# A change to a kernel

A Trainium2 kernel in raw Bass. Each change is traced through the code before it is run; then its result is given, and at the end why.

## The inputs

The reference program's inputs, by name, type and shape:

~~~text
L0_attn_x: float32 [4, 512, 128]
L0_attn_W_kv_down: float32 [128, 128]
L0_attn_W_k_up: float32 [128, 128]
L0_attn_W_v_up: float32 [128, 128]
L0_attn_W_q: float32 [128, 128]
L0_attn_W_q_rope: float32 [128, 32]
L0_attn_W_k_rope: float32 [128, 32]
L0_attn_W_o: float32 [128, 128]
L0_ffn_sW1: float32 [1, 128, 512]
L0_ffn_sb1: float32 [1, 512]
L0_ffn_sW2: float32 [1, 512, 128]
L0_ffn_sb2: float32 [1, 128]
L0_ffn_rW1: float32 [15, 128, 256]
L0_ffn_rb1: float32 [15, 256]
L0_ffn_rW2: float32 [15, 256, 128]
L0_ffn_rb2: float32 [15, 128]
L0_ffn_gW: float32 [128, 15]
L0_ffn_gb: float32 [15]
L0_c: float32 [4, 128]
L0_wmod: float32 [128, 768]
L1_attn_w_qkv: float32 [8, 16, 48]
L1_attn_w_proj: float32 [8, 16, 16]
L1_attn_b_proj: float32 [128]
L1_ffn_Wr: float32 [128, 8]
L1_ffn_br: float32 [8]
L1_ffn_ln_g: float32 [128]
L1_ffn_ln_b: float32 [128]
L1_ffn_W1: float32 [8, 128, 512]
L1_ffn_b1: float32 [8, 512]
L1_ffn_W2: float32 [8, 512, 128]
L1_ffn_b2: float32 [8, 128]
L1_c: float32 [4, 128]
L1_wmod: float32 [128, 768]
~~~

## The kernel

This version passes the check below. Parts that the changes do not touch are left out, as marked.

~~~python
from contextlib import ExitStack
import concourse.bass as bass
import numpy as np
from concourse import mybir
F32 = mybir.dt.float32
F32R = mybir.dt.float32r
BF16 = mybir.dt.bfloat16
I32 = mybir.dt.int32
ALU = mybir.AluOpType
ACT = mybir.ActivationFunctionType
AX = mybir.AxisListType
P = 128
NB, T, D = 4, 512, 128
# ... lines 14 to 17 left out
E0, E1 = 15, 8
TOP = 3
CPR = 2 * E0 + 4
# ... lines 21 to 42 left out
BLK = 256
CAP = T * NB // BLK
SPARSE = NB - 1
CAP0 = T * SPARSE // BLK
# ... lines 47 to 52 stand in the diff
    p = np.arange(P)
    c[:, C_ID:C_ID + P] = np.eye(P)
# ... lines 55 to 76 left out
class Signal:
    def __init__(self, sem, keys):
        self.sem, self.keys, self.left = sem, list(keys), set(keys)
        self.value = {key: n + 1 for n, key in enumerate(self.keys)}
        assert len(self.value) == len(self.keys)
    def by(self, ins, key):
        self.left.remove(key)
        ins.then_inc(self.sem, 1)
        return ins
    def wait_ge(self, eng, key):
        eng.wait_ge(self.sem, self.value[key])
        if eng.engine == mybir.EngineType.SP:
            eng.nop(nofuse=True)
class Steps:
    def __init__(self, eng, sem):
        self.eng, self.sem, self.n = eng, sem, 0
    def step(self, ins):
        ins.then_inc(self.sem, 1)
        self.n += 1
        self.eng.wait_ge(self.sem, self.n)
# ... lines 97 to 99 left out
    at = {q: [] for q in range(-1, NQ)}
    for G in range(4 * NG):
        spread = (((-5, (0, 1, 2)), (-4, (3, 4, 5)), (-3, (6, 7))), ((-6, (0, 1)), (-5, (2, 3)), (-4, (4, 5)), (-3, (6, 7))))[L]
        for q, ns in spread:
# ... lines 104 to 119 left out
LAST0 = {(0, "d"): ["T.ot3"], (1, "d"): ["T.on"], (2, "b"): ["mt1"], (2, "d"): ["T.proj"], (3, "b"): ["T.ns"], (3, "d"): ["T.na"],
         (4, "b"): ["T.n1", "T.n2"], (4, "d"): ["T.n3"], (5, "b"): ["ot0", "T.ne"], (6, "b"): ["mt2"], (6, "d"): ["T.ln2"], (7, "b"): ["T.hin"],
         (7, "d"): ["T.lg", "T.ht"], (8, "b"): ["T.ex"], (8, "d"): ["T.rt1"], (9, "b"): ["ot1", "T.rt2"], (10, "b"): ["mt3"], (10, "d"): ["T.rk", "bt"],
         (11, "d"): ["T.gt"], (13, "b"): ["ot2"]}
LEAD = [["P.ns", "P.na", "P.n1", "P.n2", "P.n3", "P.ne", "P.ln1", "P.rp", "P.q", "P.rs", "P.k", "P.v"], []]
# ... lines 125 to 138 stand in the diff
         "T.ex", "T.m2", "T.m3", "T.rt1", "T.rt2", "T.rk", "T.he"]
MISC = ["ot0", "ot1", "ot2", "ot3", "on", "proj", "ln2", "lg", "gt", "rk", "mt0", "mt1", "mt2", "mt3",
        "ln1", "rp", "rs", "q", "k", "v", "xy0", "xy1", "xy2", "xy3", "tb0", "tb1", "tb2", "tb3", "tb4", "wo0", "wo1", "ht"]
def named(entry, a, to):
    kind, _, name = entry.rpartition(".")
# ... lines 144 to 146 left out
def beside_quad(a, q, place):
    entries = (LAST0 if a == NB - 1 else TABLE[a // NB]).get((q, place), [])
    first = [("wo0", 0)] if (a, q, place) == (0, 1, "d") else [("c2", NB - 1)] if (a, q, place) == (NB, 11, "d") else []
    lo = a // NB * NB
# ... lines 151 to 176 left out
def build(nc, a, out):
    ctx = ExitStack()
    with ctx:
        def sem(name):
            return ctx.enter_context(nc.semaphore(name))
        def sig(name, keys):
            return Signal(sem(name), keys)
        cursor = [16512]
        def put(name, shape, dt=F32, at=None):
            size = int(np.prod(shape[1:])) * (2 if dt == BF16 else 4)
            if at is None:
                at, cursor[0] = cursor[0], cursor[0] + (size + 63) // 64 * 64
            return nc.alloc_sbuf_tensor_at(name, shape, dt, offset=at)
        def room(size):
            at, cursor[0] = cursor[0], cursor[0] + size
            return at
        KB = 1024
# ... lines 194 to 220 left out
        gateT = put("gateT", [P, T])
# ... lines 222 to 234 left out
        top = put("top", [P, NT, 8])
# ... lines 236 to 241 left out
        base0 = put("base0", [P, E0])
        idx0 = put("idx0", [P, SPARSE, NT, TOP], I32)
# ... lines 244 to 269 left out
        wst = [put("wst0", [P, 4, T], at=at_ring), put("wst1", [P, 4, T], at=at_ring + 8 * KB), put("wst2", [P, 4, T], at=wst_at)]
# ... lines 271 to 276 stand in the diff
        stage1 = put("stage1", [P, 2, 8, P], at=at_h + 8 * KB)
        blk = put("blk", [P, 6, 16, E1], at=at_h + 8 * KB)
        blkn = put("blkn", [P, 4, 16], at=at_h + 11 * KB)
        xt = put("xt", [P, BLK], at=at_h + 12 * KB)
# ... lines 281 to 311 left out
        p_o = ctx.enter_context(nc.psum_tensor("p_o", [P, T], F32))
        p_m = ctx.enter_context(nc.psum_tensor("p_m", [P, T], F32))
        xs0 = nc.dram_tensor("xs0", (STORE * BLK, D), F32).ap()
# ... lines 315 to 321 left out
        cut = sig("cut", [(Q, half) for Q in range(NQ) for half in range(2)])
# ... lines 323 to 325 left out
        full, taken = sig("misc_full", misc), sig("misc_taken", misc)
        before = dict(zip(misc[1:], misc))
# ... lines 328 to 333 left out
        gate_ready = sig("gate_ready", order_of("gt"))
# ... lines 335 to 337 left out
        routed = [v for v in units if UNIT[v][1] < E0]
        spread, gated = sig("spread", routed), sig("gated", routed)
        g_hi, g_lo, y_step = sig("g_hi", units), sig("g_lo", units), sig("y_step", units)
        y_evac = sig("y_evac", list(range(NB)))
        rope_set = sig("rope_set", [G for G in range(4 * NG) if G % NG < 3])
        htok_ready = sig("htok_ready", list(range(NB, STAGES)))
# ... lines 344 to 349 stand in the diff
        xt0_full, xh0_ready, xl0_ready, w0_here = (sig(n, blocks0) for n in ("xt0_full", "xh0_ready", "xl0_ready", "w0_here"))
# ... lines 351 to 357 stand in the diff
        w_here = sig("w_here", blocks)
        e_full, relu_done, e_hi, e_lo = (sig(n, blocks) for n in ("e_full", "relu_done", "e_hi", "e_lo"))
        y_full, yt_ready, z_full, yb_ready = (sig(n, blocks) for n in ("y_full", "yt_ready", "z_full", "yb_ready"))
        xb_in, yb_out = [sem(f"xb_in{i}") for i in range(NBLK)], [sem(f"yb_out{i}") for i in range(2)]
        row_done = sig("row_done", list(range(NB)))
        loads = [sem(f"load{i}") for i in range(9)]
        n_load = [0] * 9
        pool_set = sem("pool_set")
        cols_full, cols_ready, exp_c, silu_ready = (sem(n) for n in ("cols_full", "cols_ready", "exp_c", "silu_ready"))
        mod_full, mod_ready = sem("mod_full"), sem("mod_ready")
        kvd_full, kvd_ready, abs_full, abs_ready = (sem(n) for n in ("kvd_full", "kvd_ready", "abs_full", "abs_ready"))
        dve_set, rope_k = sem("dve_set"), sem("rope_k")
        dve_step, pool_step = sem("dve_step"), sem("pool_step")
        PIECE0 = [(which, lo, min(lo + 8, hi)) for which in range(2) for first, hi in ((0, 2 * E0), (2 * E0, CPR)) for lo in range(first, hi, 8)]
        PIECE1 = [(which, e) for which in range(2) for e in range(0, E1, 2)]
        staged0 = [sem(f"staged0_{k}") for k in range(4)]
        staged1 = [sem(f"staged1_{k}") for k in range(2)]
        split0, split1 = sig("split0", list(range(len(PIECE0)))), sig("split1", list(range(len(PIECE1))))
        head_rows = [sem(f"head_rows{s}") for s in range(3)]
        head_rows1 = [sem(f"head_rows1_{g}") for g in range(NG)]
        rope_rows = sem("rope_rows")
        m_rows = sem("m_rows")
        zeroed, scattered, stored = (sem(n) for n in ("zeroed", "scattered", "stored"))
        gathered = [sem(f"gathered{r}") for r in range(NB)]
        k_ones, k_zero = sem("k_ones"), sem("k_zero")
# ... lines 383 to 385 left out
        def apart(eng):
            eng.nop(nofuse=True)
# ... lines 388 to 396 left out
        in_units = {part for v in range(DSTEPS) for part in beside_unit(v)} | {part for n in range(NBLK0 + 3) for part in beside_block(n)}
        last_p_m = [part for part in misc if part[1] < NB and part not in in_units][-1]
# ... lines 399 to 405 stand in the diff
        def by_head(ap):
# ... lines 407 to 410 left out
        def _(sp):
# ... lines 412 to 432 left out
            def expert0(n):
                which, lo, hi = PIECE0[n]
                if n >= 4:
                    split0.wait_ge(sp, n - 4)
# ... lines 437 to 459 left out
            def rope_dma(r):
                taken.wait_ge(sp, ("rs", r))
# ... lines 462 to 469 left out
            def head_dma(G, which=(0, 1)):
# ... lines 471 to 473 left out
                elif G == 0 and 1 in which:
                    sp.wait_ge(pool_set, 5)
                    apart(sp)
                for w in which:
                    part = ("q", "k")[w]
                    taken.wait_ge(sp, (part, r))
# ... lines 480 to 482 left out
            def head1_dma(G):
# ... lines 484 to 487 left out
                taken.wait_ge(sp, ("q", NB + r))
# ... lines 489 to 491 left out
                taken.wait_ge(sp, ("k", NB + r))
# ... lines 493 to 500 left out
            def m_dma(L, G):
                taken.wait_ge(sp, (f"mt{G % NG}", NB * L + G // NG))
# ... lines 503 to 527 left out
            def second_layer(lo, hi):
                n_g, gi, go = a["L1_attn_w_qkv"].shape
# ... lines 530 to 541 stand in the diff
                    rope_dma(r + 1)
                if r == 0:
                    expert0(5)
                m_dma(0, G + 2)
                if r == 0:
# ... lines 547 to 565 stand in the diff
                    xl0_ready.wait_ge(sp, n - SLOTS)
                at = sp.value_load(btab0[0:1, 0, n:n + 1], min_val=0, max_val=STORE - 1)
                sp.dma_start(xb0[:, n % SLOTS, :, :].rearrange("p t d -> p (t d)").unsqueeze(1), blocks0_of[:, bass.ds(at, 1), :]).then_inc(xb0_in[n % SLOTS], 16)
            def block_out(n):
                yb0_ready.wait_ge(sp, n)
                at = sp.value_load(btab0[0:1, 0, n:n + 1], min_val=0, max_val=STORE - 1)
                sp.dma_start(blocks0_of[:, bass.ds(at, 1), :], yb0[:, n % 2, :, :].rearrange("p t d -> p (t d)").unsqueeze(1)).then_inc(yb0_out[n % 2], 16)
            exp_done.wait_ge(sp, (0, 16 * (4 * NG - 3) + 15))
            table0_ready.wait_ge(sp, 0)
            sp.wait_ge(scattered0, 16 * TOP * NT * SPARSE)
# ... lines 576 to 584 left out
            for n in range(10):
                sp.dma_start(xs[2048 * n:2048 * (n + 1), :].rearrange("(p b) d -> p b d", p=P),
                             hl1[:, 3:4, 0:D].broadcast_to([P, 16, D])).then_inc(zeroed, 16)
# ... lines 588 to 604 left out
            for n in range(NBLK):
                where.append(sp.value_load(btab[0:1, 0, n:n + 1], min_val=0, max_val=E1 * CAP + NBLK))
                sp.dma_start(xb[:, n, :, :].rearrange("p t d -> p (t d)").unsqueeze(1), blocks_of[:, bass.ds(where[n], 1), :]).then_inc(xb_in[n], 16)
            for n in range(NBLK):
                yb_ready.wait_ge(sp, n)
                sp.dma_start(blocks_of[:, bass.ds(where[n], 1), :], yb[:, n % 2, :, :].rearrange("p t d -> p (t d)").unsqueeze(1)).then_inc(yb_out[n % 2], 16)
# ... lines 611 to 613 left out
            sp.wait_ge(stored, 16 * NB)
        @block.gpsimd
# ... lines 616 to 622 stand in the diff
            pool.wait_ge(loads[3], n_load[3])
            half = DR // 2
            pool.tensor_copy(by_dim(rhs_abs[:, 0:P]), by_head(raw[:, 2 * P:3 * P]))
            pool.tensor_copy(rhs_abs[:, 2 * P + DR:2 * P + DR + half], rhs_abs[:, 2 * P + half:2 * P + DR])
            pool.tensor_copy(rhs_abs[:, 2 * P + DR + half:2 * P + 2 * DR], rhs_abs[:, 2 * P:2 * P + half]).then_inc(pool_set, 1)
            pool.wait_ge(loads[5], n_load[5])
            pool.tensor_scalar(by_dim(w_q0[:, :]), by_head(raw[:, 0:P]), SCALE0, None, ALU.mult)
            pool.tensor_copy(w_rope[:, DR:DR + half], w_rope[:, half:DR])
            pool.tensor_copy(w_rope[:, DR + half:2 * DR], w_rope[:, 0:half]).then_inc(pool_set, 1)
# ... lines 632 to 637 stand in the diff
            pool.memset(lg[:, :, :], 0.0)
            pool.memset(pr[:, :, :], 0.0)
            pool.memset(gate2[:, :, :], 0.0).then_inc(pool_set, 1)
            pool.wait_ge(pool_set, 4)
            pool.memset(k_op0[96:P, 2 * GH:3 * GH, :], 1.0).then_inc(pool_set, 1)
            pool.wait_ge(pool_set, 5)
# ... lines 644 to 654 left out
            def weights0(n, step):
                which, lo, hi = PIECE0[n]
# ... lines 657 to 666 left out
            def weights1(n):
# ... lines 668 to 670 left out
                hi, lo = (w1[:, which, part, e:e + 2, :, :].rearrange("p e c n -> p e (c n)") for part in range(2))
                steps.step(pool.tensor_copy(r32(hi), src))
                split1.by(pool.tensor_tensor(r32(lo), src, hi, ALU.subtract), n)
            def second_weights():
                pool.wait_ge(loads[8], n_load[8])
                pool.tensor_scalar(w_qkv[:, 0:D], w_qkv[:, 0:D], SCALE1, None, ALU.mult)
                pool.wait_ge(cols_ready, 1)
                pool.tensor_copy(b_cols[:, :, 0:4], cols[:, R_B1:R_B1 + C1].rearrange("p (e c) -> p e c", c=4))
                pool.tensor_copy(b_cols[:, :, 4:5], cols[:, R_B2:R_B2 + E1].unsqueeze(2)).then_inc(pool_set, 1)
# ... lines 680 to 684 left out
                tri = ring[:, at:at + 2, P * kc:P * (kc + 1)]
                cut.by(pool.affine_select(tri, tri, [[0, 2], [1, P]], ALU.is_ge, fill, base=0, channel_multiplier=-1), (Q, half))
# ... lines 687 to 694 stand in the diff
            for G in range(3):
                for half in range(2):
                    rope_copy(G, 0, half)
            for r in range(NB):
                for k in range(8 * NG):
                    cut_half(4 * NG * r + k // 2, k % 2)
                    if k < 4 and r:
                        rope_copy(4 * r + 2, k // 2, k % 2)
                    elif 16 <= k < 20 and r < NB - 1:
# ... lines 704 to 714 stand in the diff
                        scatter0(r - 2, k)
                    elif r == 3 and k >= 22:
# ... lines 717 to 721 left out
            table0_ready.wait_ge(pool, 0)
            split0.wait_ge(pool, len(PIECE0) - 1)
# ... lines 724 to 726 left out
            for n in range(NBLK0):
                e = pool.value_load(btab0[0:1, 1, n:n + 1], min_val=0, max_val=E0 - 1)
                if n >= 4:
                    y0_full.wait_ge(pool, n - 4)
# ... lines 731 to 736 stand in the diff
                    pool.memset(gate3[:, :], 0.0).then_inc(gate3_clear, 1)
            def gather0(r):
                for k in range(TOP):
                    for t in range(NT):
                        pool.indirect_dma_start(yg0[r][:, k, t, :], None, xs0,
                                                bass.IndirectOffsetOnAxis(ap=idx0[:, r, t, k:k + 1], axis=0)).then_inc(gathered0[r], 16)
            y0_full.wait_ge(pool, NBLK0 - 1)
            yt0_ready.wait_ge(pool, NBLK0 - 1)
            for i in range(2):
                pool.wait_ge(yb0_out[i], 16 * ((NBLK0 + 1 - i) // 2))
# ... lines 747 to 751 left out
            pool.tensor_scalar(hl1[:, 7, :], hl1[:, 3, :], cst[:, C_HM:C_HM + 1], None, ALU.add).then_inc(k_ones, 1)
            pool.wait_ge(k_ones, 1)
            added0.wait_ge(pool, 0)
# ... lines 755 to 759 left out
            def add_bias(s):
                xn_ready.wait_ge(pool, ("P.ne", s))
                taken.wait_ge(pool, ("tb3", NB - 1))
# ... lines 763 to 765 left out
            def modulate(s):
                xn_ready.wait_ge(pool, ("T.ne", s))
                if s > NB:
                    xn3_ready.wait_ge(pool, ("he", s - 1))
                else:
                    added0.wait_ge(pool, SPARSE - 1)
# ... lines 772 to 775 left out
            def scatter(s):
# ... lines 777 to 779 left out
                taken.wait_ge(pool, ("rk", s))
# ... lines 781 to 813 left out
        def _(act):
# ... lines 815 to 817 left out
            act.activation(kvdT[:, :], singles[0][:, 0:P], ACT.Copy).then_inc(kvd_ready, 1)
# ... lines 819 to 832 stand in the diff
                L, r = s // NB, s % NB
                key = (name, s)
                src = bank(key)
                if name in ("on", "ln1", "ln2", "q", "k", "rs", "v", "gt", "ht", "mt0", "mt1", "mt2", "mt3", "tb0", "tb1", "tb2", "tb3", "tb4"):
# ... lines 837 to 862 left out
                elif name == "rs":
# ... lines 864 to 867 left out
                    if s == 0:
                        taken.wait_ge(act, key)
# ... lines 870 to 877 left out
                elif name == "v":
                    if s == 0:
                        act.wait_ge(pool_set, 4)
                    if s >= 2:
                        pv_done.wait_ge(act, ((s - 2) // NB, NG * NT * ((s - 2) % NB + 1) - 1))
                    apart(act)
# ... lines 884 to 890 stand in the diff
                        apart(act)
                    take(key, act.activation(r32((gateT, gate3)[r == 3][32 * r:32 * r + 32, :]), src[0:32, :], ACT.Copy))
                elif name == "ex":
                    logits_ready.wait_ge(act, ("lg", s))
                    E = (E0, E1)[L]
                    rt_exp.by(act.activation(pr[:, :, 0:E], lg[:, :, 0:E], ACT.Exp), key)
# ... lines 897 to 902 stand in the diff
                    apart(act)
                    h_hi_ready.by(act.activation(r32(h[:, r, 0, :]), hF[:, :], ACT.Copy), key)
                elif name == "ht":
                    split0.wait_ge(act, len(PIECE0) - 1)
                    if s:
                        act.wait_ge(scattered0, 16 * TOP * NT * s)
                    apart(act)
                    take(key, act.activation(h_tok0[:, :, :].rearrange("p t d -> p (t d)"), src[:, :], ACT.Copy))
                elif name == "tb4":
                    y0_full.wait_ge(act, NBLK0 - 1)
# ... lines 913 to 948 left out
            def routed_rows():
                def rounded_rows(n):
                    xt0_full.wait_ge(act, n)
                    if n >= 2:
                        e0_full.wait_ge(act, n - 2)
                    apart(act)
                    xh0_ready.by(act.activation(r32(xt0_hi[:, n % 2, :]), singles[1][:, 0:BLK], ACT.Copy), n)
                def hidden(n):
                    e0_full.wait_ge(act, n)
                    w0_here.wait_ge(act, n)
                    if n >= 3:
                        e0_lo.wait_ge(act, n - 3)
# ... lines 961 to 979 left out
            def dense():
                for v in range(DSTEPS):
# ... lines 982 to 993 left out
                    if 1 <= v <= len(units):
# ... lines 995 to 1001 left out
                        else:
                            y0_full.wait_ge(act, NBLK0 - 1)
# ... lines 1004 to 1055 left out
            for L in range(2):
                for name, b in lead_parts(L):
                    part(name, b)
                if L == 0:
                    act.wait_ge(rope_rows, R_ROWS)
                    apart(act)
                    for G in range(3):
# ... lines 1063 to 1069 stand in the diff
                for s in range(NB * L, NB * L + NB):
                    attention(s)
# ... lines 1072 to 1079 left out
        def _(pe):
# ... lines 1081 to 1083 left out
            pe.transpose(p_m[:, 0:R_N], rows[:, :], cst[0:R_N, C_ID:C_ID + R_N]).then_inc(cols_full, 1)
# ... lines 1085 to 1087 left out
            pe.wait_ge(pool_set, 2)
# ... lines 1089 to 1101 left out
            def part(name, s):
# ... lines 1103 to 1107 left out
                if key in before:
                    taken.wait_ge(pe, before[key])
# ... lines 1110 to 1116 left out
                elif name in ("ln1", "ln2"):
                    xn_ready.wait_ge(pe, (("P.ne", "T.ne")[name == "ln2"], s))
# ... lines 1119 to 1126 left out
                elif name == "gt":
                    gate_ready.wait_ge(pe, key)
                    for t in range(NT):
                        ins = pe.transpose(dst[0:32, P * t:P * (t + 1)], gate2[:, t, :], ident)
                elif name == "rk":
                    E = (E0, E1)[L]
# ... lines 1133 to 1176 left out
            def max_unit(L, m):
# ... lines 1178 to 1193 left out
                hi = T if L else max(2 * P, P * (qt + 1))
# ... lines 1195 to 1263 left out
            def routed_rows():
# ... lines 1265 to 1273 left out
                def first_layer(n):
# ... lines 1275 to 1280 left out
                    for c in range(2):
                        dst = pairs[n % 2][:, 0, BLK * c:BLK * (c + 1)]
                        hi, lo = (r32(wst0[n % 4][:, half, P * c:P * (c + 1)]) for half in range(2))
# ... lines 1284 to 1287 left out
                def second_layer(n):
                    e0_lo.wait_ge(pe, n)
                    if n >= 2:
                        yt0_ready.wait_ge(pe, n - 2)
                    elif n == 0:
                        oT_ready.wait_ge(pe, (0, 4 * NG - 1))
                    else:
                        taken.wait_ge(pe, last_p_m)
                    dst = (p_o, p_m)[n % 2][:, 0:BLK]
                    for c in range(2):
                        hi, lo = (r32(wst0[n % 4][:, 2 + half, P * c:P * (c + 1)]) for half in range(2))
                        pe.matmul(dst, hi, r32(hid0_hi[:, n % 3, c, :]), start=(c == 0), stop=False)
                        pe.matmul(dst, hi, r32(hid0_lo[:, n % 3, c, :]), start=False, stop=False)
                        ins = pe.matmul(dst, lo, r32(hid0_hi[:, n % 3, c, :]), start=False, stop=(c == 1))
                    y0_full.by(ins, n)
                def rows_out(n):
                    yt0_ready.wait_ge(pe, n)
# ... lines 1305 to 1322 left out
            def dense():
                def hidden(v):
# ... lines 1325 to 1329 left out
                    else:
                        gelu0_done.wait_ge(pe, NBLK0 - 1)
                        yb0_ready.wait_ge(pe, NBLK0 - 1)
                    for c in range(2):
                        hi, lo = (r32(w0[:, 0, half, 2 * u + c, :]) for half in range(2))
# ... lines 1335 to 1338 left out
                def spread_gate(v):
                    e = UNIT[v][1]
                    if e == 0:
# ... lines 1342 to 1359 stand in the diff
                        pe.matmul(dst[:, :], r32(id_r[:, :]), r32(h[:, r, 1, :]), start=False, stop=False)
                    g_lo.wait_ge(pe, v)
                    for c in range(2):
                        hi, lo = (r32(w0[:, 1, half, 2 * u + c, :]) for half in range(2))
# ... lines 1364 to 1367 left out
                split0.wait_ge(pe, len(PIECE0) - 1)
# ... lines 1369 to 1377 left out
            def expert_blocks():
# ... lines 1379 to 1388 left out
                def first_layer(n):
# ... lines 1390 to 1395 left out
                    for c in range(4):
                        dst = pairs[n % 2][:, c // 2, BLK * (c % 2):BLK * (c % 2) + BLK]
                        hi, lo = (r32(wst[n % 3][:, half, P * c:P * (c + 1)]) for half in range(2))
# ... lines 1399 to 1402 left out
                def second_layer(n):
                    e_lo.wait_ge(pe, n)
                    if n >= 2:
                        yt_ready.wait_ge(pe, n - 2)
                    dst = (p_o, p_m)[n % 2][:, 0:BLK]
                    for c in range(4):
                        hi, lo = (r32(wst[n % 3][:, 2 + half, P * c:P * (c + 1)]) for half in range(2))
                        pe.matmul(dst, hi, r32(hid1_hi[:, n % 2, c, :]), start=(c == 0), stop=False)
                        pe.matmul(dst, hi, r32(hid1_lo[:, n % 2, c, :]), start=False, stop=False)
                        ins = pe.matmul(dst, lo, r32(hid1_hi[:, n % 2, c, :]), start=False, stop=(c == 3))
                    y_full.by(ins, n)
# ... lines 1414 to 1445 left out
        def _(dve):
# ... lines 1447 to 1479 left out
            def modulation(L):
                dve.wait_ge(mod_full, L + 1)
                step(dve.tensor_copy(modT[:, L, :, :].rearrange("p j b -> p (j b)"), p_o[:, 6 * NB * L:6 * NB * (L + 1)]))
                if L == 0:
                    dve.tensor_scalar(modT[:, 0, 1, :], modT[:, 0, 1, :], 1.0, None, ALU.add).then_inc(mod_ready, 1)
# ... lines 1485 to 1493 left out
                dve.tensor_scalar(modT[:, :, 4, :], modT[:, :, 4, :], 1.0, None, ALU.add).then_inc(mod_ready, 1)
            def take(key, ins):
                taken.by(ins, key)
            def part(name, s):
# ... lines 1498 to 1500 left out
                E, k = (E0, E1)[L], (TOP, 1)[L]
# ... lines 1502 to 1508 left out
                if name[:2] in ("P.", "T."):
                    kind, what = name[0], name[2:]
                    if what == "ns":
                        if kind == "T":
                            taken.wait_ge(dve, ("proj", s))
                        elif s == 0:
                            dve.wait_ge(loads[1], n_load[1])
                        elif s < NB:
                            dve.wait_ge(loads[4], n_load[4])
                        norm_stats(kind, x[:, r, :, :])
                    elif what == "na":
                        norm_seed(kind)
                    elif what == "ne":
                        if kind == "T" and s < STAGES - 1 and ("ln1", s + 2) in full.value and (s + 2) // NB == L:
                            full.wait_ge(dve, ("ln1", s + 2))
# ... lines 1524 to 1560 left out
                elif name in ("q", "k"):
                    hi_ready.wait_ge(dve, key)
                    n = 2 * (name == "k")
                    hi, lo = (hl1[:, 2 * n, :], hl1[:, LOW1[name], :]) if L else (hl[:, n, :], hl[:, n + 1, :])
# ... lines 1565 to 1575 left out
                elif name == "lg":
                    take(key, dve.tensor_tensor(lgv, src[:, 0:16 * NT].rearrange("p (t e) -> p t e", t=NT)[:, :, 0:E],
                                                b_rt[L][:, :].unsqueeze(1).broadcast_to([P, NT, E]), ALU.add))
                    taken.wait_ge(dve, key)
# ... lines 1580 to 1590 left out
                elif name == "rt2":
# ... lines 1592 to 1598 left out
                    if L == 0:
                        if s:
                            full.wait_ge(dve, ("gt", s - 1))
# ... lines 1602 to 1605 left out
                        gate_ready.by(dve.tensor_tensor(r32(gate2[:, :, 16:32]), gate[:, :, :], gate2[:, :, 0:16], ALU.subtract), ("gt", s))
                    if ("rk", s) in full.value:
                        step(dve.tensor_scalar(oh[:, :, 0:E], pr[:, :, left:16], -2.0, None, ALU.is_equal))
                        oh_ready.by(dve.tensor_copy(oh_bf[:, :, 0:E], oh[:, :, 0:E]), ("rk", s))
# ... lines 1610 to 1621 stand in the diff
                    same, full_k = blk0[:, 0:NT * TOP * E].rearrange("p (t k e) -> p t k e", t=NT, k=TOP), [P, NT, TOP, E]
                    step(dve.tensor_tensor(same, rank[:, :, 0:E].unsqueeze(2).broadcast_to(full_k), top[:, :, 0:TOP].unsqueeze(3).broadcast_to(full_k),
# ... lines 1624 to 1649 left out
            def add_experts(r):
                y = yg0[r]
                dve.wait_ge(gathered0[r], 16 * TOP * NT)
                taken.wait_ge(dve, ("tb4", NB - 1))
# ... lines 1654 to 1657 left out
                for k in range(1, TOP):
                    for t in range(NT):
                        ins = dve.scalar_tensor_tensor(out=y[:, 0, t, :], in0=y[:, k, t, :], scalar=gate0[:, r, t, k:k + 1], in1=y[:, 0, t, :],
                                                       op0=ALU.mult, op1=ALU.add)
                    step(ins)
# ... lines 1663 to 1668 stand in the diff
                cnt, nb, cum, first = (blk0[:, lo:lo + E] for lo in (328, 344, 360, 376))
                ex, at_0, which = (blk0[:, lo:lo + N] for lo in (392, 424, 456))
                step(dve.tensor_scalar(first, iota[:, 0:E], float(ROOM0), 1.0, ALU.mult, ALU.add))
# ... lines 1672 to 1687 left out
            def max_unit(L, m):
# ... lines 1689 to 1695 left out
                hi = T if L else P * (qt + 1)
# ... lines 1697 to 1739 left out
            def routed_rows():
                def low_rows(n):
                    xh0_ready.wait_ge(dve, n)
                    if n >= 2:
                        e0_full.wait_ge(dve, n - 2)
                    apart(dve)
                    xl0_ready.by(dve.tensor_tensor(r32(xt0_lo[:, n % 2, :]), singles[1][:, 0:BLK], xt0_hi[:, n % 2, :], ALU.subtract), n)
                def low_hidden(n):
                    e0_hi.wait_ge(dve, n)
                    if n >= 3:
                        y0_full.wait_ge(dve, n - 3)
                    apart(dve)
                    e0_lo.by(dve.tensor_tensor(r32(hid0_lo[:, n % 3, :, :]), hid0[:, n % 3, :, :], hid0_hi[:, n % 3, :, :], ALU.subtract), n)
                def result(n):
                    y0_full.wait_ge(dve, n)
# ... lines 1755 to 1758 left out
                def rows_out(n):
                    z0_full.wait_ge(dve, n)
                    if n >= 2:
                        dve.wait_ge(yb0_out[n % 2], 16 * (n // 2))
                    apart(dve)
# ... lines 1764 to 1773 stand in the diff
                        rows_out(n - 3)
                    for name, b in beside_block(n):
# ... lines 1776 to 1791 left out
            def block_table():
                N = NBLK
                cnt, nb, cum, cmp = (blk[:, i, 0, :] for i in range(4))
                taken.wait_ge(dve, ("rk", STAGES - 1))
# ... lines 1796 to 1813 left out
            def expert_blocks():
# ... lines 1815 to 1822 left out
                def low_hidden(n):
                    e_hi.wait_ge(dve, n)
                    if n >= 2:
                        y_full.wait_ge(dve, n - 2)
                    apart(dve)
                    e_lo.by(dve.tensor_tensor(r32(hid1_lo[:, n % 2, :, :]), hid1[:, n % 2, :, :], hid1_hi[:, n % 2, :, :], ALU.subtract), n)
# ... lines 1829 to 1853 left out
            for r in range(NB):
# ... lines 1855 to 1857 left out
                    ins = dve.scalar_tensor_tensor(out=yg[:, r, t, :], in0=yg[:, r, t, :], scalar=gate1[:, r, t:t + 1], in1=tabs[:, 2, r, :],
                                                   op0=ALU.mult, op1=ALU.mult)
# ... lines 1860 to 1866 stand in the diff
            assert not s.left, s.left
# ... lines 1868 to 1886 left out
~~~

## The check

Each version is built for the chip and then run in the instruction-level simulator with its race detector on. The run must end, and the outputs must be finite and agree with the reference within bounds. A version can fail by a data race, a semaphore race, a deadlock, NaN or inf, wrong values, a read of memory that it has not written, or a refusal by the build. The simulator fills memory that was never written with NaN and refuses most reads of bytes that still belong to an earlier tile.

## Change 1, to the kernel above

~~~diff
--- before.py
+++ after.py
@@ -47,6 +47,7 @@
 ROOM0 = CAP0 * BLK
 NBLK0 = (TOP * T * SPARSE + E0 * (BLK - 1)) // BLK
 STORE = E0 * CAP0 + NBLK0 - TOP * T * SPARSE // BLK
+SPARE = STORE - E0 * CAP0
 SLOTS = 8
 def constants():
     c = np.zeros((P, C_N + 3 * P), np.float32)
@@ -125,14 +126,14 @@
 WEIGHT_STEP = {at: n for n, at in enumerate([(0, k) for k in (*range(6, 16), *range(20, 24), *range(28, 32))]
                                             + [(1, k) for k in range(4, 16)])}
 UNITS = CPR // 2
-UNIT = [(r, u) for r in range(SPARSE) for u in (E0, E0 + 1)] + [(NB - 1, u) for u in range(UNITS)]
+UNIT = [(0, E0), (0, E0 + 1)] + [(NB - 1, u) for u in range(5)] + [(r, u) for r in (1, 2) for u in (E0, E0 + 1)] + [(NB - 1, u) for u in range(5, UNITS)]
 LAST = [max(v for v, (q, u) in enumerate(UNIT) if q == r) for r in range(NB)]
 DEPTH = 3
 DSTEPS = len(UNIT) + DEPTH + 3
 BESIDE0 = {1: ["T.ot3"], 3: ["T.on"], 4: ["T.proj"], 6: ["T.ns"], 7: ["T.na"], 8: ["T.n1"], 9: ["T.n2"], 10: ["T.n3"], 11: ["T.ne"],
            13: ["T.ln2"], 15: ["T.hin"], 16: ["T.lg"], 18: ["T.ex"], 20: ["T.rt1"], 22: ["T.rt2"], 24: ["T.gt"]}
-BESIDE = {1: ["tb4"], 7: ["c0"], 8: ["tb0"], 9: ["P.ns"], 10: ["P.na", "tb1"], 11: ["P.n1", "P.n2"], 12: ["P.n3", "P.ne"], 13: ["P.ln1"], 14: ["tb2"],
-          15: ["P.q"], 16: ["tb3"], 17: ["P.k"], 18: ["wo1"], 19: ["P.v"], DSTEPS - 2: ["c1"]}
+BESIDE = {1: ["tb4"], 8: ["c0"], 9: ["P.ns"], 10: ["P.na"], 11: ["P.n1", "P.n2"], 12: ["P.n3", "P.ne"], 13: ["P.ln1"], 14: ["tb0"],
+          15: ["P.q"], 16: ["P.k"], 17: ["tb1"], 18: ["P.v"], 19: ["tb2"], 20: ["tb3"], 21: ["wo1"], DSTEPS - 2: ["c1"]}
 for _r in range(NB):
     BESIDE.setdefault(LAST[_r] + DEPTH + 1, []).insert(0, f"xy{_r}")
 DRAIN = ["T.ot3", "T.on", "T.proj", "T.ns", "T.na", "T.n1", "T.n2", "T.n3", "T.ne", "T.ln2", "T.hs", "T.lg", "T.ha", "T.m1",
@@ -271,6 +272,7 @@
         at_h = room(16 * KB)
         h = put("h", [P, NB, 2, T], at=at_h)
         stage0 = put("stage0", [P, 4, 8, P], at=at_h)
+        zero0 = put("zero0", [P, T], at=at_h + 8 * KB)
         h_tok0 = put("h_tok0", [P, NT, D], at=at_h + 12 * KB)
         blk0 = put("blk0", [P, T], at=at_h + 14 * KB)
         tabs = put("tabs", [P, 4, NB, D], at=at_h)
@@ -344,6 +346,7 @@
         bias_added = sig("bias_added", list(range(NB, STAGES)))
         xn3_ready = sig("xn3_ready", order_of("he"))
         oh_ready = sig("oh_ready", order_of("rk"))
+        idx_ready = sig("idx_ready", list(range(SPARSE)))
         blocks = list(range(NBLK))
         blocks0 = list(range(NBLK0))
         table0_ready, table_ready = sig("table0_ready", [0]), sig("table_ready", [0])
@@ -351,7 +354,9 @@
         e0_full, gelu0_done, e0_hi, e0_lo = (sig(n, blocks0) for n in ("e0_full", "gelu0_done", "e0_hi", "e0_lo"))
         y0_full, yt0_ready, z0_full, yb0_ready = (sig(n, blocks0) for n in ("y0_full", "yt0_ready", "z0_full", "yb0_ready"))
         xb0_in, yb0_out = [sem(f"xb0_in{i}") for i in range(SLOTS)], [sem(f"yb0_out{i}") for i in range(2)]
-        scattered0, gate3_clear, zeroed0, zeros_set = (sem(n) for n in ("scattered0", "gate3_clear", "zeroed0", "zeros_set"))
+        scattered0, gate3_clear = (sem(n) for n in ("scattered0", "gate3_clear"))
+        CLEARS = [5, 5, 7]
+        zeroed0, zeros_set = [sem(f"zeroed0_{r}") for r in range(SPARSE)], sem("zeros_set")
         gathered0 = [sem(f"gathered0_{r}") for r in range(SPARSE)]
         added0 = sig("added0", list(range(SPARSE)))
         xt_full, xh_ready, xl_ready = (sig(n, blocks) for n in ("xt_full", "xh_ready", "xl_ready"))
@@ -399,7 +404,7 @@
         first_bank = {("rp", 0): singles[0][:, :], ("q", 0): singles[1][:, :], ("rs", 0): pairs[0][:, 0, :], ("k", 0): pairs[1][:, 0, :]}
         def bank(part):
             return first_bank[part] if part in first_bank else singles[0] if part in in_units else p_m
-        acc = [p_o, p_m, p_o, p_m]
+        acc = [p_o, p_o, p_o, p_m]
         M_ROWS, H_ROWS, H_ROWS1, R_ROWS = 32, 16 * 6, 16 * 5, 16 * 6
         TERM = [(0, 0, 1), (0, 1, 0)]
         HIGH1, LOW1 = {"q": slice(0, 2), "k": slice(4, 7, 2)}, {"q": 2, "k": 5}
@@ -530,12 +535,29 @@
                 for g in range(n_g * lo // 2, n_g * hi // 2):
                     load(8, w_qkv[gi * g:gi * (g + 1), go * g:go * (g + 1)], a["L1_attn_w_qkv"][g])
                     load(8, w_out[1][gi * g:gi * (g + 1), gi * g:gi * (g + 1)], a["L1_attn_w_proj"][g])
+            def clear(n):
+                if n < 5 * SPARSE:
+                    part, e = n // 5, 3 * (n % 5)
+                    if n == 5:
+                        sp.wait_ge(zeros_set, 1)
+                        apart(sp)
+                    zeros = zero0 if part else gateT
+                    room = xs0[0:E0 * ROOM0, :].rearrange("(e j p b) d -> p j e (b d)", e=E0, j=SPARSE, p=P)
+                    sp.dma_start(room[:, part, e:e + 3, :], zeros[:, :].unsqueeze(1).broadcast_to([P, 3, T])).then_inc(zeroed0[part], 16)
+                else:
+                    first = (E0 * CAP0 + (n - 5 * SPARSE) * SPARE // 2) * BLK
+                    sp.dma_start(xs0[first:first + SPARE // 2 * BLK, :].rearrange("(p u b) d -> p u (b d)", p=P, b=2),
+                                 zero0[:, 0:2 * D].unsqueeze(1).broadcast_to([P, SPARE // 2, 2 * D])).then_inc(zeroed0[SPARSE - 1], 16)
+            clears = iter(range(sum(CLEARS)))
             for r in range(NB):
                 G = NG * r
                 m_dma(0, G + 1)
                 head_dma(G + 3)
-                if r == 2:
-                    second_layer(0, 1)
+                if r == 0:
+                    sp.wait_ge(pool_set, 4)
+                    apart(sp)
+                for _ in range((1, 1, 1, 3)[r]):
+                    clear(next(clears))
                 if r == 0:
                     expert0(4)
                 if r < NB - 1:
@@ -547,19 +569,27 @@
                     expert0(6)
                 if r < NB - 1:
                     head_dma(G + 4)
+                    for _ in range((1, 1, 2)[r]):
+                        clear(next(clears))
                 m_dma(0, G + 3)
-                if r == 2:
-                    second_layer(1, 2)
                 if r == 0:
                     expert0(7)
                 if r < NB - 1:
                     head_dma(G + 5)
                     if r == 0:
                         expert0(8)
+                    if r < 2:
+                        clear(next(clears))
                     m_dma(0, G + 4)
                     head_dma(G + 6)
+                    for _ in range((1, 2, 2)[r]):
+                        clear(next(clears))
                 if r == 0:
                     expert0(9)
+            for r in range(SPARSE):
+                sp.wait_ge(zeroed0[r], 16 * CLEARS[r])
+            apart(sp)
+            second_layer(0, 2)
             blocks0_of = xs0.rearrange("(b p t) d -> p b (t d)", t=2, p=P)
             def block_in(n):
                 if n >= SLOTS:
@@ -616,7 +646,6 @@
         def _(pool):
             steps = Steps(pool, pool_step)
             pool.memset(w_out[1][:, :], 0.0)
-            pool.memset(gateT[:, :], 0.0).then_inc(zeros_set, 1)
             pool.memset(w_qkv[:, :], 0.0).then_inc(pool_set, 1)
             pool.wait_ge(pool_set, 1)
             steps.step(pool.memset(k_op0[96:P, 0:2 * GH, :], 1.0))
@@ -632,6 +661,7 @@
             pool.wait_ge(pool_set, 3)
             pool.memset(vaug[:, :, :, :, HD:HD + 1], 1.0)
             pool.memset(gate[:, :, :], 1.0)
+            pool.memset(gateT[:, :], 0.0)
             pool.memset(pw[:, :, :], -1.0)
             for L in range(2):
                 pool.memset(topk[L][:, :, :], -1.0)
@@ -687,8 +717,8 @@
             def scatter0(s, i):
                 if i == 0:
                     taken.wait_ge(pool, ("ht", s))
-                    taken.wait_ge(pool, ("rk", s))
-                    pool.wait_ge(zeroed0, 16 * (STORE // 8))
+                    idx_ready.wait_ge(pool, s)
+                    pool.wait_ge(zeroed0[s], 16 * CLEARS[s])
                     apart(pool)
                 t, k = i // TOP, i % TOP
                 pool.indirect_dma_start(xs0, bass.IndirectOffsetOnAxis(ap=idx0[:, s, t, k:k + 1], axis=0), h_tok0[:, t, :], None).then_inc(scattered0, 16)
@@ -704,11 +734,13 @@
                         rope_copy(4 * r + 4, k // 2 % 2, k % 2)
                     elif 24 <= k < 28 and r < NB - 1:
                         rope_copy(4 * r + 5, k // 2 % 2, k % 2)
+                    elif (r, k) == (1, 17):
+                        split0.wait_ge(pool, len(PIECE0) - 1)
+                        apart(pool)
+                        pool.memset(zero0[:, :], 0.0).then_inc(zeros_set, 1)
                     elif (r, k) in WEIGHT_STEP:
                         n = WEIGHT_STEP[r, k]
                         weights0(n // 3, n % 3)
-                    elif (r, k) == (3, 12):
-                        second_weights()
                     if r in (1, 2) and k >= 28:
                         scatter0(r - 1, k - 28)
                     elif r in (2, 3) and 4 <= k < 12:
@@ -731,6 +763,8 @@
                     apart(pool)
                 pool.tensor_copy(b_blk0[:, n % 4, :].unsqueeze(1), b0_of[:, bass.ds(e, 1), :])
                 w0_here.by(pool.tensor_copy(r32(wst0[n % 4][:, :, :].unsqueeze(2)), w0_of[:, :, bass.ds(e, 1), :]), n)
+                if n == 20:
+                    second_weights()
                 if n == 12:
                     full.wait_ge(pool, ("proj", NB - 1))
                     apart(pool)
@@ -819,14 +853,6 @@
             act.wait_ge(abs_full, 1)
             act.activation(w_abs[:, :], singles[1][:, 0:256], ACT.Copy)
             act.activation(w_rope[:, 2 * DR:4 * DR], singles[1][:, 256:320], ACT.Copy).then_inc(abs_ready, 1)
-            def clear(lo, hi):
-                act.wait_ge(zeros_set, 1)
-                apart(act)
-                for n in range(lo, hi):
-                    first = 8 * BLK * n
-                    act.dma_start(xs0[first:first + 8 * BLK, :].rearrange("(p a b) d -> p a (b d)", p=P, b=4),
-                                  gateT[:, :].unsqueeze(1).broadcast_to([P, 4, T])).then_inc(zeroed0, 16)
-            clear(0, 4)
             def take(part, ins):
                 taken.by(ins, part)
             def part(name, s):
@@ -884,7 +910,7 @@
                     take(key, act.activation(vaug[:, s % 2, :, :, 0:HD], src[:, :].rearrange("p (t h d) -> p t h d", t=NT, d=HD), ACT.Copy))
                 elif name == "gt":
                     if r == 0:
-                        act.wait_ge(zeroed0, 16 * (STORE // 8))
+                        act.wait_ge(zeroed0[0], 16 * CLEARS[0])
                         apart(act)
                     if r == 3:
                         act.wait_ge(gate3_clear, 1)
@@ -897,6 +923,9 @@
                 elif name == "hin":
                     taken.wait_ge(act, ("ln2", s))
                     split0.wait_ge(act, len(PIECE0) - 1)
+                    if r == 2:
+                        act.wait_ge(zeroed0[1], 16 * CLEARS[1])
+                        act.wait_ge(zeroed0[2], 16 * CLEARS[2])
                     if r == 3:
                         act.wait_ge(scattered0, 16 * TOP * NT * SPARSE)
                         table0_ready.wait_ge(act, 0)
@@ -1063,7 +1092,6 @@
                         for at in (GH * G, GH * G + 2):
                             ins = act.activation(r32(k_op0[0:96, at:at + 2, :]), qk_rope[:, 1:2, :].broadcast_to([96, 2, T]), ACT.Copy)
                         ins.then_inc(rope_k, 1)
-                    clear(4, STORE // 8)
                 part("mt0", NB * L)
                 if L == 0:
                     act.wait_ge(mod_full, 2)
@@ -1342,18 +1370,17 @@
                         taken.wait_ge(pe, ("gt", NB - 1))
                         xl0_ready.wait_ge(pe, NBLK0 - 1)
                     else:
-                        gated.wait_ge(pe, v - 1)
+                        gated.wait_ge(pe, routed[routed.index(v) - 1])
                     spread.by(pe.matmul(singles[1][:, :], r32(sel[:, e:e + 1].broadcast_to([P, P])), r32(gate3[:, :]), start=True, stop=True), v)
                 def second(v):
                     r, u = UNIT[v]
                     dst = acc[r]
                     if u == (0 if r == NB - 1 else E0):
-                        if r < 2:
+                        taken.wait_ge(pe, ("gt", r))
+                        if r in (0, NB - 1):
                             yt0_ready.wait_ge(pe, NBLK0 - 1)
-                            taken.wait_ge(pe, ("gt", r))
                         else:
-                            y_evac.wait_ge(pe, r - 2)
-                            taken.wait_ge(pe, ("gt", r))
+                            y_evac.wait_ge(pe, r - 1)
                         at = slice(32 * r, 32 * r + 32)
                         pe.matmul(dst[:, :], b_2[at, :], (gateT, gate3)[r == 3][at, :], start=True, stop=False)
                         pe.matmul(dst[:, :], r32(id_r[:, :]), r32(h[:, r, 0, :]), start=False, stop=False)
@@ -1610,12 +1637,12 @@
                 elif name == "rk" and L == 0:
                     step(dve.tensor_tensor(rank[:, :, 0:E], src[:, 0:16 * NT].rearrange("p (t e) -> p t e", t=NT)[:, :, 0:E],
                                            base0[:, :].unsqueeze(1).broadcast_to([P, NT, E]), ALU.add))
+                    take(key, dve.tensor_tensor(base0[:, :], base0[:, :], src[:, 64:64 + E], ALU.add))
                     step(dve.tensor_tensor(rank[:, :, 0:E], rank[:, :, 0:E], oh[:, :, 0:E], ALU.mult))
-                    step(dve.tensor_tensor(base0[:, :], base0[:, :], src[:, 64:64 + E], ALU.add))
                     for t in range(NT):
                         ins = dve.max(top[:, t, :], rank[:, t, 0:E])
                     step(ins)
-                    take(key, dve.tensor_scalar(idx0[:, r, :, :], top[:, :, 0:TOP], -1.0, None, ALU.add))
+                    idx_ready.by(dve.tensor_scalar(idx0[:, r, :, :], top[:, :, 0:TOP], -1.0, None, ALU.add), r)
                     if s == 0:
                         split0.wait_ge(dve, len(PIECE0) - 1)
                         apart(dve)
@@ -1663,6 +1690,7 @@
                 step(dve.tensor_tensor(y[:, 0, :, :], y[:, 0, :, :], tab0[:, r:r + 1, :].broadcast_to([P, NT, D]), ALU.mult))
                 added0.by(dve.tensor_tensor(x_row(r), x_row(r), y[:, 0, :, :].rearrange("p t d -> p (t d)"), ALU.add), r)
             def block_table0():
+                taken.wait_ge(dve, ("rk", SPARSE - 1))
                 N, E, iota = NBLK0, E0, cst[:, C_IOTA:C_IOTA + 32]
                 at, full_n = hT[:, 0:N * E].rearrange("p (n e) -> p n e", n=N), [P, N, E]
                 over, until = (blk0[:, lo:lo + E * n].rearrange("p (a b) -> p a b", a=E) for lo, n in ((0, CAP0), (96, E)))
@@ -1764,10 +1792,10 @@
                     yb0_ready.by(dve.tensor_copy(yb0[:, n % 2, :, :].rearrange("p t d -> p (t d)"), pairs[0][:, 1, 0:BLK]), n)
                 low_rows(0)
                 for n in range(NBLK0 + 3):
+                    if 1 <= n <= NBLK0:
+                        low_hidden(n - 1)
                     if n + 1 < NBLK0:
                         low_rows(n + 1)
-                    if n < NBLK0:
-                        low_hidden(n)
                     if 2 <= n <= NBLK0 + 1:
                         result(n - 2)
                     if n >= 3:
@@ -1860,7 +1888,7 @@
                 step(ins)
                 row_done.by(dve.tensor_tensor(x_row(r), x_row(r), yg[:, r, :, :].rearrange("p t d -> p (t d)"), ALU.add), r)
         for s in (s_full, s_taken, st_full, exp_done, pv_done, oT_ready, m_hi, full, taken, hi_ready, xn_ready, logits_ready, rt_exp,
-                  gate_ready, table0_ready, xt0_full, xh0_ready, xl0_ready, w0_here, e0_full, gelu0_done, e0_hi, e0_lo, y0_full, yt0_ready,
+                  gate_ready, table0_ready, idx_ready, xt0_full, xh0_ready, xl0_ready, w0_here, e0_full, gelu0_done, e0_hi, e0_lo, y0_full, yt0_ready,
                   z0_full, yb0_ready, added0, h_hi_ready, h_lo_ready, hid_full, gelu_done, spread, gated, g_hi, g_lo, y_step, y_evac, rope_set, htok_ready,
                   bias_added, xn3_ready, oh_ready, split0, split1, xt_full, xh_ready, xl_ready, w_here, e_full, relu_done, e_hi, e_lo,
                   y_full, yt_ready, z_full, yb_ready, row_done):
~~~

### Trace

1. Hunks in order.
 - SPARE is new.
 - UNIT is reordered, so LAST and BESIDE move.
 - `zero0` [P, T] is placed at at_h + 8 KB, over stage0 and h.
 - Signal `idx_ready` is new.
 - `zeroed0` becomes three semaphores with CLEARS = [5, 5, 7].
 - acc becomes p_o, p_o, p_o, p_m.
 - SP gets `clear(n)` and a distribution over r. Both `second_layer` halves move after the loop.
 - Pool: the gateT memset moves and loses `zeros_set`. scatter0 waits on idx_ready and zeroed0[s]. A zero0 memset is added at (1, 17), and second_weights moves to n == 20.
 - ACT: its clears are gone, and the gt and hin waits change.
 - PE: the spread and second waits change.
 - DVE: in rk, take moves earlier and idx_ready is added. block_table0 waits on rk, and low_hidden moves in the loop. The closing list gains idx_ready.

2. Constants. CAP0 = 512*3//256 = 6 and ROOM0 = 1536. NBLK0 = (4608 + 3825)//256 = 32. STORE = 90 + 32 - 18 = 104, so SPARE = 14. `xs0[0:E0 * ROOM0, :]` has 23040 rows = 15 * 3 * 128 * 4, so room is [128, 3, 15, 512]. The slice for one clear is [128, 3, 512], which matches the broadcast source. For n = 15 and 16, first is block 90 and 97, with 1792 rows = 128 * 7 * 2. The end is block 104 = STORE. The shapes agree.

3. Do the trip counts match CLEARS? For r = 0: 1 + 1 + 1 + 1 = 4, n = 0..3. For r = 1: 1 + 1 + 1 + 2 = 5, n = 4..8. For r = 2: 1 + 2 + 0 + 2 = 5, n = 9..13. For r = 3: 3, n = 14..16. The total is 17 = sum(CLEARS). The semaphores get 5, 5 and 5 + 2 DMAs, so each wait of 16 * CLEARS[r] is reachable provided every clear is issued.

4. Who writes the zero sources? For n = 0..4 the source is gateT. Pool does `pool.memset(gateT[:, :], 0.0)` before the gate2 memset that increments pool_set to 4, and SP does `sp.wait_ge(pool_set, 4)` at r == 0. Pool cores each take instructions in order, so completion of the later memset covers the earlier one. That source is ordered.

5. For n >= 5 the source is zero0. SP does `if n == 5: sp.wait_ge(zeros_set, 1)`. The only increment printed is `pool.memset(zero0[:, :], 0.0).then_inc(zeros_set, 1)`, since the old one on the gateT memset is removed. Is that line reached? It sits in an elif chain inside `for r ... for k in range(8 * NG)`:
 - `if k < 4 and r:`
 - `elif 16 <= k < 20 and r < NB - 1:` giving rope_copy(4 * r + 4, ...)
 - `elif 24 <= k < 28 and r < NB - 1:`
 - `elif (r, k) == (1, 17):` giving wait split0, memset zero0.

 Trips for r = 1: at k = 3 the first arm is taken. At k = 15 the WEIGHT_STEP arm is taken (index 29, piece 9, step 2). At k = 16 the second arm is taken. At k = 17, 16 <= 17 < 20 holds and 1 < 3 holds, so the second arm is again taken and rope_copy(8, 0, 1) is emitted. The test (1, 17) stands later in the same chain and is never evaluated true. For any other (r, k) it is false. The memset is therefore never emitted.

6. Could the chain be broken between the printed lines? The numbering closes this. The `elif 16 <= k < 20` line is the last before the diff's block, and the hunk starts with its body `rope_copy(4 * r + 4, k // 2 % 2, k % 2)`. For k = 16..19, k // 2 % 2 gives 0, 0, 1, 1 and k % 2 gives 0, 1, 0, 1, which is exactly the copying of both halves. The arm is whole, and the new arm hangs from it.

7. Consequence. zeros_set stays 0. SP issues n = 4 at the top of r = 1, then comes to n = 5 after head_dma(8) and stops at zeros_set >= 1. Nothing behind it on SP is issued: m_dma(0, 7), head_dma(9) and the later clears. Attention of row 1 and after lacks its rows. scatter0(1, 0) would also need zeroed0[1] = 80, which stays 0. PE, ACT and DVE run dry behind these, so the program cannot end. This holds on every schedule. The semaphore is created with `sem(...)`, not with sig, so the assertion `assert not s.left` does not look at it and the trace of the kernel completes.

8. Is some fault met before that? gt at r == 0 waits `zeroed0[0]` for 80. n = 4 is issued before SP's stop, so gateT's overwrite is ordered and does not block. scatter0(0) needs only part 0: stage 0 has at most 512 rows per expert, inside part j = 0. It is ordered.

9. rk: take now follows the second read of src (`src[:, 64:64 + E]`), and the rank read is behind a step. The later lines read rank, top and base0 only. idx0 is guarded by idx_ready(s), incremented for r = 0..2, which equals its three keys. block_table0 takes a wait on base0 with `taken.wait_ge(dve, ("rk", SPARSE - 1))`.

10. UNIT has 2 + 5 + 4 + 12 = 23 entries, as before (6 + 17). LAST = 1, 8, 10, 22, so xy falls at 5, 12, 14, 26, and DSTEPS = 29. Rows 0, 1, 2 share p_o in turn through `y_evac.wait_ge(pe, r - 1)`, with row 3 open in p_m, a different bank. The routed index gives the previous routed unit, so v = 7 to 10 are skipped rightly. Some lines of gating and evacuation are left out, but they lie after the stop.

11. DVE order in routed_rows: low_hidden(31) falls at n = 32, inside `1 <= n <= NBLK0`, so all 32 keys are made. second_weights at n == 20 waits on loads[8], which SP would issue before the block loads; no cycle appears there. The hin wait at r == 2 guards h row 2 at 8..12 KB against zero0's readers, but it too would never be met.

12. Weighing. The clears, shapes and bank sharing hold up. The memset of zero0 stands in a dead elif arm, so SP's wait on zeros_set has no increment. This is certain, and it is met in row 1 of the first layer, before any of the later changed regions. The forecast is a deadlock.

Verdict before the run: it deadlocks (chance of passing: 2 in 100).

### Result

The version deadlocked.

~~~text
DeadlockException: Deadlock detected!
simulate(): machine quiescent with 17 timeline(s) still parked — deadlock:
  core 0 I-12649: parked on SemWait { wait: SyncWait { sync_type: semaphore, id: 100, ant_name: Some("s_full"), wait_mode: sem_ge_imm, wait_value: Some(68), wait_reg: None }, receive_overhead_ns: 7 }
  core 0 I-2402: parked on SemWait { wait: SyncWait { sync_type: semaphore, id: 103, ant_name: Some("exp_done"), wait_mode: sem_ge_imm, wait_value: Some(114), wait_reg: None }, receive_overhead_ns: 35 }
  core 0 I-412: parked on SemWait { wait: SyncWait { sync_type: semaphore, id: 160, ant_name: Some("zeros_set"), wait_mode: sem_ge_imm, wait_value: Some(1), wait_reg: None }, receive_overhead_ns: 0 }
[cut]
~~~

## Trying a fix

Step 5 found this: I-412 is SP's wait for `zeros_set` at 1, whose memset sits in the shadowed arm (1, 17). Pool's wait, likely `exp_done` at 114, is the cut at k = 24. At k = 20 no arm claims row 1, so no `rope_copy` is lost.

~~~diff
--- before.py
+++ after.py
@@ -735,5 +735,5 @@
                     elif 24 <= k < 28 and r < NB - 1:
                         rope_copy(4 * r + 5, k // 2 % 2, k % 2)
-                    elif (r, k) == (1, 17):
+                    elif (r, k) == (1, 20):
                         split0.wait_ge(pool, len(PIECE0) - 1)
                         apart(pool)
~~~

At (1, 20) the earlier arms are false and the last weight piece, ending at (1, 15), is already split. The failed run likely had Pool past that point, so SP's wait is met without a new cycle. The clears of parts 1 and 2 then run for the first time, as do the reordered units; left-out lines there may hide another fault. A pass is likelier than not. Chance of passing: 80 in 100.

The patched version failed with a data race.

~~~text
RaceCondition: Single-core race (core 0)
READ(x_71) without proper synchronization with prior op WRITE(x_71) which is DVE instruction #690, but this READ is only synchronized with DVE instructions through #689.
Prior Instruction I-13811 : DVE TensorTensor wait:S[dve_step]>=204 out=[dt.float32@x_71_set:[[2048, 128], [1, 512]]] in=[dt.float32@x_71_set:[[2048, 128], [1, 512]], dt.float32@yg_rope_122_set:[[1536, 128], [1, 512]]] op=AluOpType.add  update:S[added0]++1
Current Instruction I-13815 : DVE BNStats out=[dt.float32@statsP_82_set:[[24, 128], [1, 6]]] in=[dt.float32@x_71_set:[[2048, 128], [1, 128]]] 
  Fi
~~~

### A second try, on top of the first

The first fault is gone: the run gets past the wait on `zeros_set`, and a fault that it hid now shows. I-13811 updates `added0`, so it is the last line of `add_experts`. I-13815, a BNStats into `statsP_82`, reads `x_71` and is ordered only through DVE #689, while the add is #690. The message is cut after that. The change moved `c0` in `BESIDE` from 7 to 8, beside `P.ns` at 9, and `tb0` from 8 to 14. In the new `UNIT`, v = 7 to 10 are not routed, where formerly all from 6 on were. Likely a DVE wait for gating or a table formerly covered the add. The repair can make DVE wait on `added0`; at the add, it serves all three rows and any reader.

~~~diff
--- before.py
+++ after.py
@@ -1690,4 +1690,5 @@
                 step(dve.tensor_tensor(y[:, 0, :, :], y[:, 0, :, :], tab0[:, r:r + 1, :].broadcast_to([P, NT, D]), ALU.mult))
                 added0.by(dve.tensor_tensor(x_row(r), x_row(r), y[:, 0, :, :].rearrange("p t d -> p (t d)"), ALU.add), r)
+                added0.wait_ge(dve, r)
             def block_table0():
                 taken.wait_ge(dve, ("rk", SPARSE - 1))
~~~

DVE itself has just issued the increment to r + 1, so the new wait cannot deadlock, and it puts every later DVE instruction behind the write to x. No count changes, and Pool's wait on `added0` is untouched. The remaining risk is another ordering that the old unit order supplied by accident in left-out dense or second-layer lines, which have not yet run. A pass is likelier than not. Chance of passing: 77 in 100.

The patched version passed the check.

The run confirms both patches together, simulator only; the patched version was not run on a chip. The wait cures the race; it also orders later DVE work that does not read x behind the add. "all from 6 on were" is false: the old `UNIT` ended with unrouted v = 21 and 22. "any reader" holds for later DVE instructions; a reader on another engine still has to be ordered after the add, for example by a wait on `added0` or on a later DVE instruction. What formerly covered the add was a guess at left-out lines.

## Why change 1 failed

The deciding rule is Python's elif order together with a wait that has no increment; it comes from the code and the message. The earlier kernel incremented `zeros_set` on an unconditional gateT memset. The change kept that memset, moved it, and removed its increment.

A chip would hang too (not run): the instruction is absent from the program. The Trainium skill's page on debugging hangs lists an unsatisfiable semaphore wait as a usual cause.

The second fault follows another rule. Program order on DVE does not by itself make a later DVE read see an earlier write: the Trainium skill's page "VectorE: DVE Perf Modes" reports stale reads between consecutive DVE operations without a semaphore. `added0` was incremented, but among the printed lines only Pool waited on it. Before the change the order came likely from some other DVE wait, in left-out lines, between `c0` at 7 and `P.ns` at 9.

The trace in hindsight. Step 5 decided it, step 6 closed the doubt that the chain might be broken, and step 7 carried it to SP's stop. Recounted: 4 + 5 + 5 + 3 = 17 clears, index 29 as piece 9 step 2, 23 units, DSTEPS 29.

Beside the verdict, one sentence is false and one is too broad. Step 9 says the later lines of `rk` read rank, top and base0 only; after the moved `take` the multiply also reads `oh`, and no printed line there reads base0, though none reads src either, so its conclusion stands. Step 7 says that attention of row 1 lacks its rows, which holds for its last group alone: `m_dma(0, 7)` is not issued, but the calls before SP's stop include `m_dma(0, 6)` and `head_dma(8)`, and the wait for `exp_done` 114, at 16 steps per group, falls in group 7, the last of row 1.

Steps 10 and 11 rested partly on left-out gating, evacuation and load lines; the patched version passed with those orders in place. The trace named no second fault. Step 10 recounted the new units but did not ask whether `norm_stats` on DVE is ordered after the add that increments `added0`. The first try's run shows that it was not, and the patched version adds that wait.

To carry over. When a semaphore's only increment moves into an arm of an elif chain over loop indices, evaluate every earlier arm at exactly those indices before trusting that the instruction is emitted. A plain semaphore outside the closing `assert not s.left` check will not reveal the missing increment at build time. When work is reordered, also look for same-engine reads that relied on a wait standing between them and the write.
